# A change to a kernel

A Trainium2 kernel in raw Bass. Each change is traced through the code before it is run; then its result is given, and at the end why.

## The inputs

From the reference program:

~~~python
kernel_name = 'mk_macaron_d2_jaxref_r8_de8af8'
~~~

The reference program's inputs, by name, type and shape:

~~~text
L0_attn_xq: float32 [8, 512, 128]
L0_attn_time_mix_k: float32 [1, 1, 128]
L0_attn_time_mix_v: float32 [1, 1, 128]
L0_attn_time_mix_r: float32 [1, 1, 128]
L0_attn_time_mix_g: float32 [1, 1, 128]
L0_attn_time_decay: float32 [16]
L0_attn_time_faaaa: float32 [16]
L0_attn_W_r: float32 [128, 128]
L0_attn_W_k: float32 [128, 128]
L0_attn_W_v: float32 [128, 128]
L0_attn_W_g: float32 [128, 128]
L0_attn_W_o: float32 [128, 128]
L0_attn_ln_w: float32 [128]
L0_attn_ln_b: float32 [128]
L0_ffn_w_router: float32 [128, 8]
L0_ffn_w_gating: float32 [128, 8]
L0_ffn_w_gate: float32 [8, 128, 512]
L0_ffn_w_up: float32 [8, 128, 512]
L0_ffn_w_down: float32 [8, 512, 128]
L1_attn_w_qkv: float32 [3, 16, 8, 128]
L1_attn_w_o: float32 [128, 128]
L1_ffn_router_w: float32 [8, 128]
L1_ffn_router_b: float32 [8]
L1_ffn_expert_w: float32 [8, 128, 128]
L1_ffn_expert_b: float32 [8, 128]
~~~

## The kernel

This version passes the check below. Parts that the changes do not touch are left out, as marked.

~~~python
from contextlib import ExitStack
import concourse.bass as bass
import numpy as np
from concourse import mybir
F32 = mybir.dt.float32
F16 = mybir.dt.float16
BF16 = mybir.dt.bfloat16
ALU = mybir.AluOpType
ACT = mybir.ActivationFunctionType
AX_X = mybir.AxisListType.X
ds = bass.ds
P = 128
# ... lines 13 to 24 left out
NB, S, C = 8, 512, 128
SUB = S // P
NS = NB * SUB
E, F = 8, 512
# ... lines 29 to 35 left out
CHUNKS = E * FC
AHEAD = 3
HSLOTS = 4
LEAD = 2 * SUB
# ... lines 40 to 57 left out
def build(nc, x, ffn_router, ffn_w, lin, col, bias, con, half, big, out):
    with ExitStack() as ctx:
        def sb(name, cols, dt=F32):
            return ctx.enter_context(nc.sbuf_tensor(name, [P, cols], dt))
        def sem(name):
            return ctx.enter_context(nc.semaphore(name))
# ... lines 64 to 66 left out
        x_tok = sb("x_tok", NS * C)
# ... lines 68 to 161 left out
        e_prob = [carve(SUB) for _ in range(2)]
        e_out = [carve(S, F16) for _ in range(2)]
        e_pick = carve(S)
# ... lines 165 to 205 left out
        def stack_tile(t, odd, g, rows=slice(0, P), a=0, n=S):
# ... lines 207 to 210 left out
        def sub(t, s, n=1):
            return t[:, ds(s * P, n * P)]
# ... lines 213 to 221 left out
        def xseq(t, b, before=0):
# ... lines 223 to 229 left out
        s_x = [sem(n) for n in ("x_loaded_first", "x_loaded_second", "x_loaded_rest")]
        s_fr = sem("ffn_router_loaded")
        s_con1, s_con = sem("first_consts_loaded"), sem("other_consts_loaded")
        s_lin = sem("other_weights_loaded")
        s_wraw = [sem(f"ffn_w_loaded{q}") for q in range(2)]
        s_pool_const = sem("pool_consts_set")
        s_bz = sem("bias_rows_cleared")
        s_frhi, s_frlo, s_whi, s_wlo = sem("router_hi"), sem("router_lo"), sem("ffn_w_hi"), sem("ffn_w_lo")
        s_bn, s_mv, s_var, s_rstd, s_xn, s_xT, s_xhi, s_xlo = [sem(n) for n in (
            "bn_stats_done", "mean_var_done", "var_ready", "rstd_ready", "x_norm_ready", "xT_in_psum",
            "x_hi_ready", "x_lo_ready")]
        s_lg, s_lgs, s_exp, s_cw, s_cwin = [sem(n) for n in (
            "logits_in_psum", "logits_shifted", "logits_exp", "cw_ready", "cw_in_use")]
        s_rstep = sem("routing_step")
        ROUTE_STEPS = 8
        s_g, s_u, s_s, s_h, s_hhi, s_vlo, s_plo, s_hfree = [sem(n) for n in (
            "gate_in_psum", "up_in_psum", "gate_act_ready", "h_ready", "h_hi_ready", "h_lo_ready_by_vector",
            "h_lo_ready_by_pool", "h_slot_free")]
        s_acc = sem("expert_added")
        s_ewhi, s_ewlo, s_bhi, s_blo = [sem(n) for n in ("e_w_hi", "e_w_lo", "bias_hi", "bias_lo")]
        s_elg, s_esh, s_eexp, s_erec, s_eprob, s_enot, s_eoutp, s_eout = [sem(n) for n in (
            "e_logits_in_psum", "e_logits_shifted", "e_exp", "e_sum_inverse", "e_prob_ready", "e_not_chosen",
            "e_not_chosen_transposed", "e_not_chosen_rows")]
        s_erows_in, s_erows = sem("e_rows_loaded"), sem("e_rows_set")
        s_xres = sem("e_xT_residual_in_psum")
        s_estep = sem("e_routing_step")
        E_STEPS = 4
        s_ey, s_epick, s_ez, s_eadd = [sem(n) for n in ("e_experts_in_psum", "e_expert_picked", "e_weighted", "e_added")]
        s_st = sem("stored")
        plan, seen = [], dict(F=0, E=0, R=0, M=0)
        for i, kind in enumerate(PHASES):
            plan.append(dict(i=i, kind=kind, n0=i * NS, use=seen[kind], next=PHASES[i + 1:i + 2]))
            seen[kind] += 1
        def splits(f, b):
            return f == 0 and isinstance(b, int) and b == 0
        def next_weights(ph, b):
            return bool(ph["next"]) and isinstance(b, int) and b == NB - 2
# ... lines 267 to 278 left out
        def begin(eng, i):
            if i == 0:
                return
            before = plan[i - 1]
            if before["kind"] == "F":
                eng.wait_ge(s_acc, (before["use"] + 1) * NB * E)
            if before["kind"] == "E":
                eng.wait_ge(s_eadd, (before["use"] + 1) * NS + LEAD)
            if before["kind"] == "R":
                eng.wait_ge(s_rout, NB + 1)
            if before["kind"] == "M":
                eng.wait_ge(s_mout, NB)
        s_rset, s_rexp, s_rwhi, s_rwlo = sem("rwkv_setup"), sem("rwkv_exps"), sem("rwkv_w_hi"), sem("rwkv_w_lo")
        s_rp, s_rhi, s_rlo, s_rdec, s_kp, s_khi, s_klo = [sem(n) for n in (
            "r_in_psum", "r_hi_ready", "r_lo_ready", "r_decay_ready", "k_in_psum", "k_hi_ready", "k_lo_ready")]
        s_y8, s_ysq, s_gvarp, s_gvar, s_grstd, s_gp, s_sg, s_gwide, s_grb, s_yn, s_yg, s_yghi, s_yglo, s_rop, s_rout = [
            sem(n) for n in ("gn_centred", "gn_squares", "gn_var_in_psum", "gn_var_ready",
                             "gn_rstd_ready", "g_in_psum", "silu_g_ready", "gn_rstd_repeated", "gn_rstd_in_psum", "gn_normed",
                             "y_gated", "y_hi_ready", "y_lo_ready", "rwkv_out_in_psum", "rwkv_added")]
        s_kv, s_kw, s_vbyh, s_stp, s_stm, s_state, s_av = [sem(n) for n in (
            "kv_in_psum", "k_weighted", "v_by_head", "state_in_psum", "state_masked", "state_ready", "att_used")]
        s_rrest, s_krest = sem("r_rest_in_psum"), sem("k_rest_in_psum")
        s_rstk = [sem(f"r_stack_loaded{g}") for g in range(NG)]
        s_krstk = [sem(f"k_stack_loaded{g}") for g in range(NG)]
        s_rzero, s_vcen = sem("rwkv_zeros_set"), sem("value_weights_centred")
        s_attp, s_attw = sem("att_in_psum"), sem("att_weighted")
        s_mset, s_mwhi, s_mwlo = sem("attention_setup"), sem("attention_w_hi"), sem("attention_w_lo")
        s_mqp, s_mqhi, s_mqlo, s_mkp, s_mkhi, s_mklo, s_mvp, s_mv_in = [sem(n) for n in (
            "mq_in_psum", "mq_hi_ready", "mq_lo_ready", "mk_in_psum", "mk_hi_ready", "mk_lo_ready", "mv_in_psum", "mv_ready")]
        s_yTp, s_yohi, s_yolo, s_mop, s_mout = [sem(n) for n in (
            "my_transposed", "my_hi_ready", "my_lo_ready", "attention_out_in_psum", "attention_added")]
        s_mqst = [sem(f"mq_stack_loaded{g}") for g in range(NG)]
        s_mkst = [sem(f"mk_stack_loaded{g}") for g in range(NG)]
        s_mmax = [sem(f"max_row_loaded{g}") for g in range(NG)]
        s_mTp, s_mTc, s_yraw, s_ytp, s_drec, s_ytok = [
            sem(n) for n in ("max_transposed", "max_copied", "weighted_values_copied", "weighted_values_transposed",
                             "denominator_rec", "attention_normed")]
        s_p1, s_p1used = sem("scores_by_query_in_psum"), sem("scores_by_query_used")
        s_p2, s_p2exp = sem("scores_by_key_in_psum"), sem("probs_ready")
        s_pmask, s_pvq = sem("probs_masked"), sem("probs_used")
        block = ctx.enter_context(nc.Block())
        PIECES = [[(0, 0)], [(1, 0)], [(2, 0), (3, 2 * P)]]
        TILES = [(i, r, pieces) for i, pieces in enumerate(PIECES) for r in range(HG)]
# ... lines 322 to 327 stand in the diff
            return by(parts[g * GC:(g + 1) * GC, :], PARTS)
        SCORED, USED = KT * NG, 2 * SUB
        @block.sync
        def _(sp):
            def load_x(b):
                sp.dma_start(x_tok[:, b * S:(b + 1) * S], x[:, b * S:(b + 1) * S]).then_inc(s_x[min(b, 2)], 16)
            con_first, half_first = CON["head_mean"][0], HALF["ones"][0]
            load_x(0)
            sp.dma_start(con_sb[:, 0:con_first], con[:, 0:con_first]).then_inc(s_con1, 16)
            sp.dma_start(col_sb[:], col).then_inc(s_con1, 16)
            sp.dma_start(fr_raw[:], ffn_router).then_inc(s_fr, 16)
            sp.dma_start(half_sb[:, 0:half_first], half[:, 0:half_first]).then_inc(s_con1, 16)
            for e in range(E):
                if e >= 2:
                    sp.wait_ge(s_wlo, 3 * (e - 1))
                q = e % 2
                sp.dma_start(raw[:, 3 * F * q:3 * F * (q + 1)], ffn_w[e]).then_inc(s_wraw[q], 16)
# ... lines 345 to 349 left out
            sp.dma_start(con_sb[:, con_first:], con[:, con_first:]).then_inc(s_con, 16)
            sp.dma_start(half_sb[:, half_first:], half[:, half_first:HALF_LOADED]).then_inc(s_con, 16)
            sp.dma_start(big_sb[:], big).then_inc(s_con, 16)
            sp.wait_ge(s_wlo, 3 * E)
            sp.dma_start(raw[:, 0:LIN_N], lin).then_inc(s_lin, 16)
            sp.wait_ge(s_bz, 1)
            sp.dma_start(bias_raw[32:33, :], bias[0:1, :]).then_inc(s_lin, 16)
            sp.dma_start(bias_raw[64:65, :], bias[1:2, :]).then_inc(s_lin, 16)
            sp.wait_ge(s_lin, 48)
            def rwkv():
                sp.wait_ge(s_rzero, SUB + 3)
                def load(b, ready, parts, stack, done):
                    sp.wait_ge(ready, b + 1)
                    if b > 1:
                        sp.wait_ge(s_attp, SUB * (b - 1))
                    for g in range(NG):
                        sp.dma_start(stack_tile(stack, b % 2, g), stack_rows(parts, g)).then_inc(done[g], 16)
# ... lines 367 to 375 left out
            sp.dma_start(e_rows[0:E, :], half[0:E, EXPERT_ROWS:HALF_N]).then_inc(s_erows_in, 16)
            def attention():
                sp.wait_ge(s_mset, 2)
                def q_load(b, g):
                    sp.wait_ge(s_mqlo, b + 1)
                    if b > 1:
                        sp.wait_ge(s_p2, SCORED + KT * (NG * (b - 2) + g + 1))
                    sp.dma_start(q_stack[b % 2][g], stack_rows(q_parts, g)).then_inc(s_mqst[g], 16)
                def k_load(b, g):
                    sp.wait_ge(s_mklo, b + 1)
                    if b > 1:
                        sp.wait_ge(s_p2, SCORED + KT * (NG * (b - 2) + g + 1))
                    sp.dma_start(k_stack[b % 2][g], stack_rows(k_parts, g)).then_inc(s_mkst[g], 16)
                def max_rows(u):
                    b, g = u // NG, u % NG
                    sp.wait_ge(s_mTc, u + 1)
                    sp.dma_start(q_stack[b % 2][g][MAX_ROW:P:HR, :], max_row[0:HG * SUB, :]).then_inc(s_mmax[g], 16)
# ... lines 393 to 396 left out
                for b in range(NB):
# ... lines 398 to 408 left out
                    max_rows(u + 2)
                    max_rows(u + 3)
# ... lines 411 to 420 stand in the diff
                pool.wait_ge(s_var, n + SUB)
                pool.tensor_tensor(ln_rstd[:], ln_var[:], neg_half[:, 0:SUB], ALU.pow).then_inc(s_rstd, SUB)
# ... lines 423 to 430 left out
            def ffn(ph, start, rest):
                f, n0 = ph["use"], ph["n0"]
                r0, c0, q0 = f * NB, f * NB * CHUNKS, f * NB * E
                def exps(r, q):
                    pool.wait_ge(s_lgs, r + 1)
                    c = slice(q * 2 * E, (q + 1) * 2 * E)
                    pool.tensor_tensor(lg_exp[:, c], e_const[:], lg_shift[:, c], ALU.pow).then_inc(s_exp, 1)
# ... lines 438 to 451 left out
                def body(b, last):
                    c = c0 + b * CHUNKS
                    for k in range(CHUNKS):
                        if not (last and k + 2 >= CHUNKS):
                            h_low(c + k + 2, (k + 2) % CHUNKS, opens_late(f, b) and k + 2 < CHUNKS)
                        if opens_late(f, b):
                            rwkv(plan[ph["i"] - 1], k)
                        if not f and next_weights(ph, b) and k % 4 == 0 and 0 < k <= 4 * SUB:
                            pool.memset(v_by_head[k // 4 - 1], 0.0).then_inc(s_rzero, 1)
                        if not f and next_weights(ph, b) and k == 20:
                            for t in (r_parts, kr_parts):
                                pool.memset(t[:, (PARTS - 1) * S:PARTS * S], 0.0).then_inc(s_rzero, 1)
# ... lines 464 to 469 stand in the diff
                            clear_bias()
                        if k == 16 and f and next_weights(ph, b):
# ... lines 472 to 479 left out
            def moe(ph):
                n0, use = ph["n0"], ph["use"]
                t0 = use * NS
                def norm(bx):
                    n = n0 + SUB * bx
                    pool.wait_ge(s_rstd, n + SUB)
                    pool.wait_ge(s_xT, n)
                    for q in range(SUB):
                        ins = pool.tensor_scalar(x_norm[:, q * P:(q + 1) * P], sub(x_tok, SUB * (bx % NB) + q), ln_neg[:, q:q + 1],
                                                 ln_rstd[:, q:q + 1], ALU.add, ALU.mult)
                    ins.then_inc(s_xn, SUB)
                def add(b):
                    pool.wait_ge(s_ez, t0 + SUB * (b + 1) + SUB)
                    pool.tensor_tensor(seq(x_tok, b), seq(x_tok, b), e_z[b % 2], ALU.add).then_inc(s_eadd, SUB)
                if use == 0:
                    begin(pool, ph["i"])
                    pool.memset(q_parts[:, 3 * S:4 * S], 0.0).then_inc(s_mset, 1)
                    pool.memset(k_parts[:, 3 * S:4 * S], M_UP).then_inc(s_mset, 1)
                    for v in v_aug:
                        pool.memset(v, 0.0).then_inc(s_mset, 1)
                    pool.wait_ge(s_mset, 4)
# ... lines 501 to 515 stand in the diff
                    n = n0 + SUB * bx
                    pool.wait_ge(s_rstd, n + SUB)
                    pool.wait_ge(s_xT, n)
                    for q in range(SUB):
                        ins = pool.tensor_scalar(x_norm[:, q * P:(q + 1) * P], sub(x_tok, SUB * (bx % NB) + q), ln_neg[:, q:q + 1],
                                                 ln_rstd[:, q:q + 1], ALU.add, ALU.mult)
                    ins.then_inc(s_xn, SUB)
# ... lines 523 to 533 left out
                last = NB + 2 if ph["next"] else NB
# ... lines 535 to 546 left out
            def attention(ph, start, rest):
# ... lines 548 to 584 left out
        def _(act):
# ... lines 586 to 701 left out
            def moe(ph, start, rest):
                n0, use = ph["n0"], ph["use"]
                t0, b0 = use * NS, use * NB
                prep_at = (6, 5)[use]
                def exps(b):
                    act.wait_ge(s_esh, b + 1)
                    act.activation(e_exp, e_shift, ACT.Exp, scale=W_DOWN).then_inc(s_eexp, 1)
                def weights(b, odd):
                    act.wait_ge(s_erec, b + 1)
                    act.activation(e_prob[odd], e_rec, ACT.Copy, scale=0.5 * W_DOWN).then_inc(s_eprob, 1)
                def others(b, odd, at=4):
                    act.wait_ge(s_eoutp, b + 1)
                    if not isinstance(b, int) or b > 1:
                        act.wait_ge(s_ey, SUB * b - SUB)
                    act.activation(e_out[odd][0:E, :], bank(at)[0:E], ACT.Copy, scale=E_OUT).then_inc(s_eout, 1)
                def weigh(t, b, k, odd):
                    act.wait_ge(s_epick, t + 3)
                    act.wait_ge(s_eprob, b + 1)
                    act.wait_ge(s_eadd, SUB * b + SUB)
                    c = slice(k * P, (k + 1) * P)
                    act.activation(e_z[odd][:, c], e_pick[:, c], ACT.Copy, scale=e_prob[odd][:, k:k + 1]).then_inc(s_ez, 1)
                def prep_xlo(b, bx):
                    act.wait_ge(s_xres, b + 1)
                    act.activation(xseq(x_lo, bx), prep_psum(prep_at), ACT.Copy).then_inc(s_xlo, SUB)
# ... lines 726 to 729 left out
                if use and start:
# ... lines 731 to 739 left out
                    if what in range(SUB):
                        weigh(t0 + SUB * b + what, b0 + b, what, b % 2)
                if not rest:
                    return
                if use == 0:
                    begin(act, ph["i"])
                    others(b0, 0)
                def body(b, odd, prep, more):
# ... lines 748 to 755 stand in the diff
                        if k == 3 and more:
# ... lines 757 to 767 stand in the diff
                    body(0, 0, True, True)
                body(1, 1, True, True)
# ... lines 770 to 772 left out
                body(NB - 2, 0, ph["next"], True)
                body(NB - 1, 1, ph["next"], False)
            def rwkv(ph, early=None, late=None):
# ... lines 776 to 778 left out
                def high(b, at, ready, loaded, parts, done):
# ... lines 780 to 876 left out
            def attention(ph, start, rest):
# ... lines 878 to 893 left out
                def exps(u, g, t):
                    i, r, pieces = TILES[t]
                    w = TILE_W[i]
                    act.wait_ge(s_p2, SCORED + KT * u + t + 1)
                    act.wait_ge(s_pvq, SUB * u + pieces[-1][0] + 1)
                    act.activation(probs[g % 2][i][:, r * w:(r + 1) * w], bank(4 + t % 2, 0, w), ACT.Exp, scale=R_SCALE).then_inc(s_p2exp, 1)
# ... lines 900 to 922 left out
                    return
                begin(act, ph["i"])
# ... lines 925 to 938 stand in the diff
                    if before:
                        values(u - 1)
# ... lines 941 to 1001 left out
                    if prep:
                        prep_xT(n0 + SUB * b + LEAD, (b + 2) % NB, 7)
# ... lines 1004 to 1007 left out
                moe(nxt, (0, 0), False)
                moe(nxt, (0, 1), False)
# ... lines 1010 to 1017 stand in the diff
                    ffn(ph, (1, 2) if ph["i"] == 0 else (), True)
                elif ph["kind"] == "M":
                    attention(ph, 0, True)
# ... lines 1021 to 1025 left out
        def _(dve):
            def prep_bn(n, s):
                for q in range(SUB):
                    ins = dve.bn_stats(ln_stat[:, 6 * q:6 * q + 6], sub(x_tok, s + q))
                ins.then_inc(s_bn, SUB)
                dve.wait_ge(s_bn, n + SUB)
            def prep_aggr(n, negate=False):
                for q in range(SUB):
                    ins = dve.bn_aggr(ln_mv[:, 2 * q:2 * q + 2], ln_stat[:, 6 * q:6 * q + 6])
                ins.then_inc(s_mv, SUB)
                dve.wait_ge(s_mv, n + SUB)
                if negate:
                    dve.tensor_scalar(ln_neg[:], ln_mv[:, 0:2 * SUB:2], -1.0, None, ALU.mult)
                dve.tensor_scalar(ln_var[:], ln_mv[:, 1:2 * SUB:2], LN_EPS, None, ALU.add).then_inc(s_var, SUB)
            def prep_norm(n, s, parts=range(SUB)):
                if parts[0] == 0:
                    dve.wait_ge(s_rstd, n + SUB)
                    dve.wait_ge(s_xT, n)
                for q in parts:
                    ins = dve.tensor_scalar(x_norm[:, q * P:(q + 1) * P], sub(x_tok, s + q), ln_mv[:, 2 * q:2 * q + 1],
                                            ln_rstd[:, q:q + 1], ALU.subtract, ALU.mult)
                if parts[-1] == SUB - 1:
                    ins.then_inc(s_xn, SUB)
# ... lines 1049 to 1053 left out
            def ffn(ph, start, rest):
                f, n0 = ph["use"], ph["n0"]
                r0, c0, q0 = f * NB, f * NB * CHUNKS, f * NB * E
# ... lines 1057 to 1069 left out
                def exp_sums(r):
                    ex = lg_exp.rearrange("p (g s e) -> p g s e", g=SUB, s=2)
                    dve.wait_ge(s_exp, SUB * (r + 1))
                    dve.tensor_reduce(sm_sum, by(lg_exp, 2 * SUB), AX_X, ALU.add).then_inc(s_rstep, 1)
                    dve.tensor_tensor(by(cw_num, SUB), ex[:, :, 0], ex[:, :, 1], ALU.mult).then_inc(s_rstep, 1)
                def cw_sums(r):
# ... lines 1076 to 1078 left out
                    dve.tensor_reduce(cw_sum, by(cw_num, SUB), AX_X, ALU.add).then_inc(s_rstep, 1)
                def cw_divisor(r):
                    step(r, 6)
                    dve.tensor_tensor(cw_den, cw_sum, cw_eps, ALU.add).then_inc(s_rstep, 1)
# ... lines 1083 to 1106 left out
                def add_expert(q, e, b):
                    dve.wait_ge(s_hfree, HSLOTS + FC * (q + 1))
                    dve.wait_ge(s_acc, q)
                    for n in range(SUB):
                        x_sub = x_tok[:, ds(b * S + n * P, P)]
                        ins = dve.scalar_tensor_tensor(x_sub, bank(2 + e % 2, n * P, (n + 1) * P), cw[:, n * E + e:n * E + e + 1], x_sub,
                                                       ALU.mult, ALU.add)
                    ins.then_inc(s_acc, 1)
                def rwkv_rates():
# ... lines 1116 to 1119 left out
                    dve.tensor_scalar(mix_scale[:, 4:8], col_("mix"), -W_UP, W_UP, ALU.mult, ALU.add).then_inc(s_rset, 1)
# ... lines 1121 to 1129 left out
                def rwkv_weights(j, k):
                    if k == 0 and j == 0:
# ... lines 1132 to 1134 left out
                        dve.scalar_tensor_tensor(by(values, H), over(g_var[:, 0:H], H, K), -1.0 / K, by(values, H), ALU.mult, ALU.add).then_inc(s_vcen, 1)
# ... lines 1136 to 1208 left out
                def body(b, last):
# ... lines 1210 to 1213 left out
                    nx = n0 + SUB * b + LEAD
                    bx = (b + 2) % NB if static else b + 2
                    for k in range(CHUNKS):
# ... lines 1217 to 1237 left out
                        if prep and k == 6:
                            if static and b >= NB - 2:
                                dve.wait_ge(s_acc, q0 + E * (bx + 1))
                            prep_bn(nx, SUB * bx)
                        if prep and k == 7:
                            prep_aggr(nx)
                        if prep and k in (10, 11):
# ... lines 1245 to 1250 stand in the diff
                        if splits(f, b) and k % FC == 3 and k < FC * (E - 2):
                            split_weight(2 + k // FC, 2)
# ... lines 1253 to 1271 left out
            def moe(ph, start, rest):
                n0, use = ph["n0"], ph["use"]
                t0, b0 = use * NS, use * NB
                def step(b, k):
                    dve.wait_ge(s_estep, b * E_STEPS + k)
                def route(b):
# ... lines 1278 to 1281 left out
                def select(b):
# ... lines 1283 to 1289 left out
                def invert_sum(b):
                    dve.wait_ge(s_eexp, b + 1)
                    dve.tensor_reduce(e_sum, by(e_exp, SUB), AX_X, ALU.add).then_inc(s_estep, 1)
                    step(b, 4)
                    dve.wait_ge(s_eprob, b)
                    dve.reciprocal(e_rec, e_sum).then_inc(s_erec, 1)
                def pick_expert(t, k):
                    dve.wait_ge(s_ey, t + 1)
# ... lines 1298 to 1303 stand in the diff
                if use == 0 and start:
                    route(b0)
                    select(b0)
                    invert_sum(b0)
                if use and start:
                    b, what = start
                    if what == "route":
                        route(b0 + b)
                    if what == "select":
                        select(b0 + b)
                    if what == "invert":
                        invert_sum(b0 + b)
                    if what == "spread":
                        prep_bn(n0 + SUB * b, SUB * b)
                    if what == "statistics":
                        statistics(b)
                    if what in range(SUB):
                        pick_expert(t0 + SUB * b + what, what)
                if not rest:
# ... lines 1323 to 1335 stand in the diff
                            if b + 3 >= NB:
                                dve.wait_ge(s_eadd, t0 + SUB * (b + 4 - NB) + LEAD)
                            if use:
                                dve.wait_ge(s_mout, b + 4)
# ... lines 1340 to 1346 stand in the diff
                        if k == 3 and more:
                            invert_sum(b0 + b + 1)
            def rwkv(ph, early=None, late=None):
# ... lines 1350 to 1361 left out
                def new_state(b, n, at=KV):
# ... lines 1363 to 1370 left out
                    dve.scalar_tensor_tensor(state[n + 1], state[n], w_chunk, st_new, ALU.mult, ALU.add).then_inc(s_state, 1)
                def weigh(u, n):
                    dve.wait_ge(s_attp, u + 1)
                    dve.wait_ge(s_av, u + 3)
                    dve.tensor_tensor(att[n % 2], psum[:, ATT * BANK:(ATT + HG) * BANK], w_intra, ALU.mult).then_inc(s_attw, 1)
                def variance(b):
                    dve.wait_ge(s_gvarp, b + 1)
                    at, a = gn_set(b)[7]
                    dve.tensor_scalar(gn_set(b)[4], bank(at, a, a + SUB * H), GN_EPS, None, ALU.add).then_inc(s_gvar, 1)
# ... lines 1380 to 1385 left out
                def gated(b):
# ... lines 1387 to 1389 left out
                    dve.scalar_tensor_tensor(y_g, y_n, col_("ln_b"), silu_g, ALU.add, ALU.mult).then_inc(s_yg, 1)
                def add(b):
                    dve.wait_ge(s_rop, b + 1)
                    dve.scalar_tensor_tensor(seq(x_tok, b), bank(gn_set(b)[6]), W_DOWN, seq(x_tok, b), ALU.mult, ALU.add).then_inc(s_rout, 1)
# ... lines 1394 to 1466 left out
            def attention(ph, start, rest):
# ... lines 1468 to 1474 left out
                def maxima(u, g, n):
                    if n == 0 and not (isinstance(u, int) and u < 2):
                        dve.wait_ge(s_mTp, u - 1)
                    dve.wait_ge(s_p1, QT * u + n + 1)
# ... lines 1479 to 1497 left out
                def add(b, at=7):
                    dve.wait_ge(s_mop, b + 2)
                    dve.scalar_tensor_tensor(seq(x_tok, b), bank(at), W_DOWN, seq(x_tok, b), ALU.mult, ALU.add).then_inc(s_mout, 1)
                if start:
                    q_low(0, 5)
# ... lines 1503 to 1513 stand in the diff
                    nx, bx = n0 + SUB * b + LEAD, (b + 2) % NB
                    if prep:
                        prep_bn(nx, SUB * bx)
# ... lines 1517 to 1572 left out
                    if prep:
                        prep_low(nx, bx, 7)
                for b in range(NB):
                    body(b)
                moe(nxt, (0, 1), False)
# ... lines 1578 to 1589 stand in the diff
            for ph in plan:
                if ph["kind"] == "F":
                    ffn(ph, (1, 3, 2) if ph["i"] == 0 else (), True)
                elif ph["kind"] == "M":
                    attention(ph, 0, True)
# ... lines 1595 to 1599 left out
        def _(pe):
# ... lines 1601 to 1606 left out
            def keep_warm(n, at):
                for _ in range(4 * n):
                    pe.matmul(bank(at, 0, P), ident16, ident16, start=True, stop=True)
# ... lines 1610 to 1613 left out
            def ffn(ph, start, rest):
                f, n0 = ph["use"], ph["n0"]
                r0, c0, q0 = f * NB, f * NB * CHUNKS, f * NB * E
                def logits(r, b):
# ... lines 1618 to 1676 left out
                def body(b, last):
                    c, q = c0 + b * CHUNKS, q0 + b * E
                    static = isinstance(b, int)
                    for k in range(CHUNKS):
# ... lines 1681 to 1697 left out
                        if k % FC == 0 and not (static and b == 0 and f == 0 and k < 2 * FC):
                            pe.wait_ge(s_acc, q + k // FC - 1)
# ... lines 1700 to 1712 left out
            def moe(ph, start, rest):
                n0, use = ph["n0"], ph["use"]
                t0, b0 = use * NS, use * NB
# ... lines 1716 to 1720 left out
                def logits(b, s, n):
# ... lines 1722 to 1729 left out
                def products(t, s, k, halves=range(2)):
                    pe.wait_ge(s_epick, t + 1)
                    for half_of in halves:
                        a = half_of * BANK
                        three(bank(2 * (k % 2) + half_of), parts(s), ecols(a, a + BANK), True, False)
                def bias_and_others(b, k, odd):
                    if k == 0:
                        pe.wait_ge(s_eout, b + 1)
                    for half_of in range(2):
                        a = half_of * BANK
                        ins = pe.matmul(bank(2 * (k % 2) + half_of), e_out[odd][:, k * P:(k + 1) * P], bias_w[:, a:a + BANK], start=False, stop=True)
                    ins.then_inc(s_ey, 1)
                def others(b, at=4):
                    pe.wait_ge(s_enot, b + 1)
                    pe.wait_ge(s_eout, b)
                    for k in range(SUB):
                        ins = pe.matmul(bank(at, k * P, (k + 1) * P)[0:E], e_not[:, k * E:(k + 1) * E], ident16, start=True, stop=True)
                    ins.then_inc(s_eoutp, 1)
# ... lines 1748 to 1754 left out
                def residual(n, bx):
                    pe.wait_ge(s_xhi, n + SUB)
                    pe.matmul(prep_psum(prep_at), e_minus, xseq(x_hi, bx), start=False, stop=True, skip_group_check=True).then_inc(s_xres, 1)
# ... lines 1758 to 1762 left out
                if use and start:
# ... lines 1764 to 1770 left out
                    if what in range(2 * SUB):
                        k = what // 2
                        if k < 2:
                            pe.wait_ge(s_p1used, QT * UNITS + 1 + k)
                        products(t0 + SUB * b + k, SUB * b + k, k, (what % 2,))
                    if what in ("bias 0", "bias 1", "bias 2", "bias 3"):
                        bias_and_others(b0 + b, int(what[-1]), b % 2)
# ... lines 1778 to 1802 stand in the diff
                        if k == 3 and more:
# ... lines 1804 to 1811 stand in the diff
                with pe.Fori(1, NB // 2 - 1) as pair:
                    for odd in range(2):
                        body(2 * pair + odd, odd, False, True, True)
                body(NB - 2, 0, False, ph["next"], True)
                body(NB - 1, 1, False, ph["next"], False)
            pe.sem_inc(s_hfree, HSLOTS)
            pe.sem_inc(s_epick, 2)
            pe.sem_inc(s_ez, SUB)
            pe.sem_inc(s_eadd, LEAD)
            for s in (s_rout, s_mop):
                pe.sem_inc(s, 1)
            def rwkv(ph, early=None, late=None):
# ... lines 1824 to 2005 left out
                pe.wait_ge(s_xlo, plan[ph["i"] + 1]["n0"] + LEAD)
                ffn(plan[ph["i"] + 1], (2,), False)
                g_proj(NB - 1)
            def attention(ph, start, rest):
# ... lines 2010 to 2023 left out
                def v_proj(b):
                    pe.wait_ge(s_mTc, NG * (b - 1) + 3 if b else 1)
                    for n in range(SUB):
                        ins = three(bank(7, n * P, (n + 1) * P), [xchunk(t, b, n, 0) for t in (x_hi, x_lo)], wv)
                    ins.then_inc(s_mvp, 1)
                def max_rows(b, g):
                    u = NG * b + g
                    if g == 0 and b > 1:
                        pe.wait_ge(s_mout, b - 1)
                    if g == 1 and b == 0:
                        pe.wait_ge(s_mv_in, 1)
                    if g == 1 and b > 0:
                        pe.wait_ge(s_xlo, n0 + SUB * b + LEAD)
                    if g == 2 and b < NB - 1:
                        pe.wait_ge(s_mklo, b + 2)
                    if g == 3 and b < NB - 1:
                        pe.wait_ge(s_mv_in, b + 2)
                    if (g > 1 and b == NB - 1) or (g == 0 and b == 1):
                        pe.wait_ge(s_mTc, u)
                    if g == 3 and b == NB - 1:
                        pe.wait_ge(s_esh, NB + 1)
                    pe.wait_ge(s_p1used, QT * (u + 1) + 2)
                    pe.transpose(bank(7, 0, P)[0:HG * SUB], neg_max[g % 2], ident).then_inc(s_mTp, 1)
                def head(r):
                    return slice(r * HR, (r + 1) * HR)
                def by_key(u, b, g, t, odd):
                    i, r, pieces = TILES[t]
                    if t == 0:
                        pe.wait_ge(s_mmax[g], 16 * (b + 1))
                    pe.wait_ge(s_p2exp, KT * u + t + 1)
                    for j, at in pieces:
                        ins = pe.matmul(bank(4 + t % 2, at, at + S - j * P), k_stack[odd][g][head(r), j * P:(j + 1) * P], q_stack[odd][g][head(r), j * P:S],
                                        start=True, stop=True)
                    ins.then_inc(s_p2, 1)
                def by_query(u, g, n, odd):
                    first, pieces = query_tile(n)
                    if n == 0:
                        pe.wait_ge(s_mqst[g], 16 * (u // NG + 1))
                        pe.wait_ge(s_mkst[g], 16 * (u // NG + 1))
                    pe.wait_ge(s_p1used, QT * u + n + 1)
                    for m, (i, at) in enumerate(pieces):
                        for x in range(2):
                            rows = head(first + x)
                            pe.matmul(bank(2 * (n % 2) + x, at, at + (i + 1) * P), q_stack[odd][g][rows, i * P:(i + 1) * P], k_stack[odd][g][rows, 0:(i + 1) * P],
                                      start=m == 0, stop=False, skip_group_check=True)
                def causal(u, n):
                    for i, at in query_tile(n)[1]:
                        for x in range(2):
                            ins = pe.matmul(bank(2 * (n % 2) + x, at + i * P, at + (i + 1) * P), ident_b, keys_after,
                                            start=False, stop=True, skip_group_check=True)
                    ins.then_inc(s_p1, 1)
# ... lines 2075 to 2108 left out
                if start == 1:
                    for c, n in ((s_p1used, 2), (s_p2exp, 2), (s_p2, SCORED), (s_pvq, USED)):
                        pe.sem_inc(c, n)
# ... lines 2112 to 2119 stand in the diff
                    out_proj(NB - 1, 6)
# ... lines 2121 to 2152 stand in the diff
                    by_key(u, b, 0, 4, odd)
                    if before:
                        weighted_values(u - 1, b - 1, 3, 1 - odd, 3)
                    by_key(u, b, 0, 5, odd)
                    by_query(u + 2, 2, 2, odd)
                    causal(u + 2, 2)
                    by_query(u + 2, 2, 3, odd)
# ... lines 2160 to 2278 left out
                    if more:
                        causal(u + 5, 2)
                        max_rows(b + 1, 0)
                    else:
                        moe(nxt, (0, 1), False)
                        pe.wait_ge(s_mout, NB - 1)
                        moe(nxt, (0, "others"), False)
                    by_key(u + 3, b, 3, 6, odd)
                    if more:
# ... lines 2288 to 2295 stand in the diff
                        by_query(u + 5, 1, 4, 1 - odd)
                    by_key(u + 3, b, 3, 9, odd)
# ... lines 2298 to 2303 stand in the diff
                    if more:
                        by_query(u + 5, 1, 5, 1 - odd)
                    by_key(u + 3, b, 3, 10, odd)
                    by_key(u + 3, b, 3, 11, odd)
                    if more:
                        causal(u + 5, 5)
# ... lines 2310 to 2312 left out
                moe(nxt, (0, "bias 1"), False)
                for j in range(2):
                    weighted_values(UNITS - 1, NB - 1, NG - 1, 1, j)
# ... lines 2316 to 2324 stand in the diff
                transpose_values(UNITS - 1)
                pe.wait_ge(s_p2exp, KT * UNITS + 2)
                moe(nxt, (2, "turn x"), False)
                moe(nxt, (1, "others"), False)
            for ph in plan:
# ... lines 2330 to 2364 left out
    after = np.where(c[None, :] > c[:, None], NEG_BIG, 0.0)
    big = np.concatenate([np.eye(P), after, after.T], axis=1)
    return (np.concatenate([con[n] for n in CON], axis=1), np.concatenate([half[n] for n in HALF], axis=1), big.astype(mybir.dt.np(BF16)))
def lay_out(v):
# ... lines 2369 to 2380 left out
    bias = np.concatenate([v["L1_ffn_expert_b"].reshape(E * C), v["L1_ffn_router_b"]])
    return dict(x=x, ffn_router=np.concatenate([v["L0_ffn_w_router"], v["L0_ffn_w_gating"]], axis=1),
                ffn_w=np.concatenate([v["L0_ffn_w_gate"], v["L0_ffn_w_up"], down], axis=2),
                lin=np.concatenate([lin[n] for n in LIN], axis=1), col=np.concatenate([col[n] for n in COL], axis=1),
                bias=np.stack([bias, bias]), con=con, half=half, big=big)
# ... lines 2386 to 2397 left out
~~~

## The check

Each version is built for the chip and then run in the instruction-level simulator with its race detector on. The run must end, and the outputs must be finite and agree with the reference within bounds. A version can fail by a data race, a semaphore race, a deadlock, NaN or inf, wrong values, a read of memory that it has not written, or a refusal by the build. The simulator fills memory that was never written with NaN and refuses most reads of bytes that still belong to an earlier tile. The race detector takes semaphore waits and drains, with what follows from them, as order. Queue order serves between TensorE's matmuls and transposes, except in the row-tile case below; on another engine it does not order a compute instruction's write after an earlier compute instruction's read, whatever the distance. It also counts as data races, when nothing orders them, two engines on one PSUM bank and 32-partition quadrant, reads included; two matmuls from different row tiles of one tiling mode into one bank and quadrant; and two Pool instructions in which different Q7 cores both read or both write the same 16 partitions, the cores being counted from each operand's start partition. A wait on an engine's compute instruction covers its earlier compute instructions. Most reads of SBUF or PSUM bytes last written under another tensor's name are refused, padding included.

## Change 1, to the kernel above

~~~diff
--- before.py
+++ after.py
@@ -322,6 +322,7 @@
         KT = len(TILES)
         UNITS = NB * NG
         QT = 6
+        OPENED = 4
         def query_tile(n):
             return (2, 0)[n % 2], ([(3, 0)], [(2, 0), (0, 3 * P)], [(1, 0)])[n // 2]
         def stack_rows(parts, g):
@@ -411,10 +412,13 @@
                     if more:
                         max_rows(u + 4)
             attention()
-            for b in range(NB):
+            for b in range(NB - 1):
                 sp.wait_ge(s_eadd, plan[-1]["use"] * NS + SUB * (b + 1) + LEAD)
                 sp.dma_start(out[:, b * S:(b + 1) * S], x_tok[:, b * S:(b + 1) * S]).then_inc(s_st, 16)
-            sp.wait_ge(s_st, 16 * NB)
+            for s in range(SUB * (NB - 1), NS):
+                sp.wait_ge(s_eadd, plan[-1]["use"] * NS + s + 1 + LEAD)
+                sp.dma_start(out[:, s * P:(s + 1) * P], sub(x_tok, s)).then_inc(s_st, 16)
+            sp.wait_ge(s_st, 16 * (NB - 1 + SUB))
         @block.gpsimd
         def _(pool):
             def prep_rstd(n):
@@ -464,6 +468,8 @@
                             pool.tensor_scalar(minus, ident16, -W_UP, None, ALU.mult).then_inc(s_rzero, 1)
                         if k == 9 and (not isinstance(b, int) or b < NB - 2 or ph["next"]):
                             prep_rstd(n0 + SUB * b + LEAD)
+                        if k == 22 and last and ph["next"] == ("E",):
+                            prep_rstd(n0 + SUB * b + LEAD + SUB)
                         if k in (7, 11, 15, 19) and not last:
                             exps(r0 + b + 1, k // 4 - 1)
                         if k == 24 and splits(f, b):
@@ -501,15 +507,17 @@
                     for v in v_aug:
                         pool.memset(by(v, SUB * H)[:, :, K:2 * K], 1.0).then_inc(s_mset, 1)
                 last = NB + 2 if ph["next"] else NB
-                prep_rstd(n0 + LEAD)
-                norm(2)
+                if use:
+                    prep_rstd(n0 + LEAD)
+                    norm(2)
                 for b in range(NB):
                     if b:
                         add(b - 1)
                     if b + 3 < last:
                         prep_rstd(n0 + SUB * (b + 3))
                         norm(b + 3)
-                add(NB - 1)
+                if use == 0:
+                    add(NB - 1)
             def rwkv(ph, late=None):
                 n0 = ph["n0"]
                 def norm(bx):
@@ -748,8 +756,8 @@
                     bx = (b + 2) % NB if isinstance(b, int) else b + 2
                     for k in range(SUB):
                         if use and isinstance(b, int) and b == 1 and k == 0:
+                            prep_xlo(b0, LEAD // SUB)
                             attention(plan[ph["i"] - 1], 3, False)
-                            prep_xlo(b0, LEAD // SUB)
                             weights(b0 + 1, 1)
                         if k == 2 and prep:
                             prep_xT(n0 + SUB * b + LEAD, bx, prep_at)
@@ -757,11 +765,12 @@
                             others(b0 + b + 1, 1 - odd)
                         if k == 3 and prep:
                             prep_xlo(b0 + b, bx)
-                        weigh(t0 + SUB * b + k, b0 + b, k, odd)
+                        if k == 0 and not more and ph["next"] == ("M",):
+                            attention(plan[ph["i"] + 1], 1, False)
+                        if more or use == 0:
+                            weigh(t0 + SUB * b + k, b0 + b, k, odd)
                         if k == 0 and more:
                             exps(b0 + b + 1)
-                        if k == 1 and not more and ph["next"] == ("M",):
-                            attention(plan[ph["i"] + 1], 1, False)
                     if more:
                         weights(b0 + b + 1, 1 - odd)
                 if use == 0:
@@ -925,14 +934,14 @@
                 nxt = plan[ph["i"] + 1]
                 act.wait_ge(s_mset, 6)
                 max_copy(0, None)
+                for t in range(OPENED):
+                    exps(0, 0, t)
                 v_copy(0, 0)
                 def body(b):
                     odd, u, before, more = b % 2, NG * b, b > 0, b < NB - 1
                     prep = b < NB - 2 or ph["next"]
-                    exps(u, 0, 0)
-                    exps(u, 0, 1)
-                    exps(u, 0, 2)
-                    exps(u, 0, 3)
+                    for t in range(0 if before else OPENED, 4):
+                        exps(u, 0, t)
                     exps(u, 0, 4)
                     max_copy(u + 1, (b, 1))
                     exps(u, 0, 5)
@@ -1010,8 +1019,8 @@
                 values(UNITS - 1)
                 moe(nxt, (0, 2), False)
                 moe(nxt, (1, "exps"), False)
+                moe(nxt, (2, "x high"), False)
                 moe(nxt, (0, 3), False)
-                moe(nxt, (2, "x high"), False)
                 moe(nxt, (1, "others"), False)
             for ph in plan:
                 if ph["kind"] == "F":
@@ -1245,6 +1254,14 @@
                             prep_norm(nx, SUB * bx, range(2 * (k - 10), 2 * (k - 10) + 2))
                         if prep and k == 18:
                             prep_low(nx, bx, 4)
+                        if last and ph["next"] == ("E",):
+                            if k == 20:
+                                dve.wait_ge(s_acc, q0 + E * (LEAD // SUB + 1))
+                                prep_bn(nx + SUB, LEAD)
+                            if k == 21:
+                                prep_aggr(nx + SUB)
+                            if k in (24, 25):
+                                prep_norm(nx + SUB, LEAD, range(2 * (k - 24), 2 * (k - 24) + 2))
                         if splits(f, b) and k % FC == 0 and k < FC * (E - 2):
                             split_weight(2 + k // FC, 0)
                             split_weight(2 + k // FC, 1)
@@ -1298,6 +1315,11 @@
                     dve.wait_ge(s_ez, t + 1)
                     experts = psum[:, 2 * (k % 2) * BANK:2 * (k % 2 + 1) * BANK]
                     dve.tensor_reduce(e_pick[:, k * P:(k + 1) * P], experts.rearrange("p (e c) -> p c e", e=E), AX_X, ALU.max).then_inc(s_epick, 1)
+                def add_picked(b, k):
+                    dve.wait_ge(s_epick, t0 + SUB * b + k + 3)
+                    dve.wait_ge(s_eprob, b0 + b + 1)
+                    x_sub = sub(x_tok, SUB * b + k)
+                    dve.scalar_tensor_tensor(x_sub, e_pick[:, k * P:(k + 1) * P], e_prob[b % 2][:, k:k + 1], x_sub, ALU.mult, ALU.add).then_inc(s_eadd, 1)
                 def statistics(bx):
                     dve.wait_ge(s_xn, n0 + SUB * bx)
                     prep_aggr(n0 + SUB * bx, True)
@@ -1323,13 +1345,14 @@
                     return
                 if use == 0:
                     begin(dve, ph["i"])
-                    prep_bn(n0 + LEAD, LEAD)
-                    statistics(2)
                 last = NB + 2 if ph["next"] else NB
                 for b in range(use, NB):
                     more = b < NB - 1
                     for k in range(SUB):
-                        pick_expert(t0 + b * SUB + k, k)
+                        if not (use and b == 1 and k == 0):
+                            pick_expert(t0 + b * SUB + k, k)
+                        if use and not more:
+                            add_picked(b, k)
                         if k == 0 and more:
                             route(b0 + b + 1)
                         if k == 0 and b + 3 < last:
@@ -1340,7 +1363,7 @@
                             prep_bn(n0 + SUB * (b + 3), SUB * ((b + 3) % NB))
                         if k == 1 and more:
                             select(b0 + b + 1)
-                        if k == 1 and not more and ph["next"] == ("M",):
+                        if k == 0 and not more and ph["next"] == ("M",):
                             attention(plan[ph["i"] + 1], 1, False)
                         if k == 2 and b + 3 < last:
                             statistics(b + 3)
@@ -1503,11 +1526,11 @@
                     k_low(0, 4)
                 if not rest:
                     return
-                begin(dve, ph["i"])
                 nxt = plan[ph["i"] + 1]
                 for u in range(2):
                     for n in range(QT):
                         maxima(u, u, n)
+                begin(dve, ph["i"])
                 def body(b):
                     odd, u, before, more = b % 2, NG * b, b > 0, b < NB - 1
                     prep = b < NB - 2 or ph["next"]
@@ -1578,12 +1601,13 @@
                 moe(nxt, (2, "spread"), False)
                 moe(nxt, (2, "statistics"), False)
                 moe(nxt, (0, 2), False)
+                moe(nxt, (1, "route"), False)
+                moe(nxt, (1, "select"), False)
                 moe(nxt, (0, 3), False)
-                moe(nxt, (1, "route"), False)
                 normalise(UNITS - 1, NB - 1, NG - 1, 1)
-                moe(nxt, (1, "select"), False)
                 moe(nxt, (3, "spread"), False)
                 out_low(NB - 1, 6)
+                moe(nxt, (1, 0), False)
                 moe(nxt, (1, "invert"), False)
                 moe(nxt, (3, "statistics"), False)
                 add(NB - 1, 6)
@@ -1778,25 +1802,27 @@
                 if not rest:
                     return
                 if use == 0:
+                    others(b0)
+                    pe.wait_ge(s_acc, 2 * NB * E - 1)
+                    products(t0 + 1, 1, 1, (0,))
+                    bias_and_others(b0, 0, 0)
                     begin(pe, ph["i"])
-                    products(t0 + 1, 1, 1)
-                    others(b0)
-                    for k in range(2):
-                        bias_and_others(b0, k, 0)
+                    products(t0 + 1, 1, 1, (1,))
+                    bias_and_others(b0, 1, 0)
                 def body(b, odd, first, prep, more):
                     nx, sx = n0 + SUB * b + LEAD, SUB * b + LEAD
                     for k in range(SUB):
                         if not (first and k < 2):
                             products(t0 + b * SUB + k, b * SUB + k, k)
                             if use and isinstance(b, int) and b == 1 and k == 0:
+                                residual(n0 + LEAD, LEAD // SUB)
                                 attention(plan[ph["i"] - 1], 3, False)
-                                residual(n0 + LEAD, LEAD // SUB)
                             if use and isinstance(b, int) and b == 1 and k == 1:
                                 attention(plan[ph["i"] - 1], 4, False)
                             bias_and_others(b0 + b, k, odd)
                         if k == (1 if first else 0) and more:
                             logits(b0 + b + 1, sx - SUB, nx)
-                        if k == 1 and not more and ph["next"] == ("M",):
+                        if k == 0 and not more and ph["next"] == ("M",):
                             attention(plan[ph["i"] + 1], 1, False)
                         if k == 2 and prep:
                             turn(nx)
@@ -1804,8 +1830,6 @@
                             others(b0 + b + 1)
                         if k == 3 and prep:
                             residual(nx, (b + 2) % NB if isinstance(b, int) else b + 2)
-                        if k == 3 and not more and ph["next"] == ("M",):
-                            attention(plan[ph["i"] + 1], 2, False)
                 if use == 0:
                     body(0, 0, True, True, True)
                 body(1, 1, False, True, True)
@@ -2112,8 +2136,6 @@
                     pe.wait_ge(s_mwlo, 1)
                     q_proj(0, 5)
                     k_proj(0, 4)
-                if start == 2:
-                    keep_warm(4, 7)
                 if start == 3:
                     transpose_out(NB - 1, 1, 6)
                 if start == 4:
@@ -2121,32 +2143,48 @@
                 if not rest:
                     return
                 nxt = plan[ph["i"] + 1]
-                pe.wait_ge(s_epick, NS + 2)
+                for n in range(2):
+                    pe.wait_ge(s_epick, NS + 1 + n)
+                    by_query(0, 0, n, 0)
+                    causal(0, n)
                 pe.wait_ge(s_xlo, n0 + LEAD)
-                for u in range(2):
-                    for n in range(QT):
-                        by_query(u, u, n, 0)
-                        causal(u, n)
-                        keep_warm(1, 6)
-                        if u == 1 and n == 1:
-                            max_rows(0, 0)
-                        if u == 1 and n == 4:
-                            v_proj(0)
+                for n in range(2, QT):
+                    by_query(0, 0, n, 0)
+                    causal(0, n)
+                    keep_warm(1, 6)
+                by_query(1, 1, 0, 0)
+                causal(1, 0)
+                keep_warm(1, 6)
+                max_rows(0, 0)
+                for n in range(1, 4):
+                    by_query(1, 1, n, 0)
+                    causal(1, n)
+                    keep_warm(1, 6)
+                for t in range(2):
+                    by_key(0, 0, 0, t, 0)
+                by_query(1, 1, 4, 0)
+                causal(1, 4)
+                for t in range(2, OPENED):
+                    by_key(0, 0, 0, t, 0)
+                v_proj(0)
+                by_query(1, 1, 5, 0)
+                causal(1, 5)
                 def body(b):
                     odd, u, before, more = b % 2, NG * b, b > 0, b < NB - 1
                     prep = b < NB - 2 or ph["next"]
                     if before:
                         weighted_values(u - 1, b - 1, 3, 1 - odd, 0)
                     by_query(u + 2, 2, 0, odd)
-                    by_key(u, b, 0, 0, odd)
-                    by_key(u, b, 0, 1, odd)
                     if before:
+                        by_key(u, b, 0, 0, odd)
+                        by_key(u, b, 0, 1, odd)
                         weighted_values(u - 1, b - 1, 3, 1 - odd, 1)
                     causal(u + 2, 0)
                     max_rows(b, 1)
                     by_query(u + 2, 2, 1, odd)
-                    by_key(u, b, 0, 2, odd)
-                    by_key(u, b, 0, 3, odd)
+                    if before:
+                        by_key(u, b, 0, 2, odd)
+                        by_key(u, b, 0, 3, odd)
                     causal(u + 2, 1)
                     if before:
                         weighted_values(u - 1, b - 1, 3, 1 - odd, 2)
@@ -2288,8 +2326,6 @@
                         by_query(u + 5, 1, 3, 1 - odd)
                         causal(u + 5, 3)
                     by_key(u + 3, b, 3, 7, odd)
-                    if not more:
-                        moe(nxt, (0, "bias 0"), False)
                     transpose_values(u + 2)
                     by_key(u + 3, b, 3, 8, odd)
                     if more:
@@ -2298,6 +2334,7 @@
                     if more:
                         causal(u + 5, 4)
                     else:
+                        moe(nxt, (0, "bias 0"), False)
                         moe(nxt, (0, 2), False)
                     if prep:
                         prep_xT_of(b)
@@ -2316,9 +2353,9 @@
                 moe(nxt, (0, 4), False)
                 moe(nxt, (0, 5), False)
                 moe(nxt, (0, "bias 2"), False)
+                moe(nxt, (1, "logits"), False)
                 for j in range(2, SUB):
                     weighted_values(UNITS - 1, NB - 1, NG - 1, 1, j)
-                moe(nxt, (1, "logits"), False)
                 moe(nxt, (0, 6), False)
                 moe(nxt, (0, 7), False)
                 moe(nxt, (0, "bias 3"), False)
~~~

### Trace

1. Hunks in the diff's order.
   - Constant `OPENED = 4`.
   - SP: the stores of batches 0..6 stay whole, batch 7 is stored in four subtiles, and all wait on `s_eadd`; the final `s_st` target becomes 16*11.
   - Pool: `prep_rstd` is added at k = 22 of the last FFN body. In `moe`, `prep_rstd`/`norm(2)` run only for use 1 and `add(NB - 1)` only for use 0.
   - ScalarE `moe`: `prep_xlo` goes before `attention(..., 3)`, attention 1 moves to k = 0, and `weigh` is dropped for the last batch of use 1.
   - ScalarE attention: four `exps` precede `v_copy`; "x high" precedes (0, 3).
   - VectorE FFN: the norm of batch 2 at k = 20, 21, 24, 25.
   - VectorE `moe`: new `add_picked` with `s_eadd` +1; attention 1 at k = 0; first pick of batch 1 moved into attention.
   - VectorE attention: `begin` after the maxima; the tail is reordered.
   - PE: `moe` opening on banks 0-4, `residual` before attention 3, `keep_warm(4, 7)` removed, attention opening split, tail reordered.

2. Norm of batch 2 in the last FFN body. Here b = 7 and nx = n0+36, so nx+SUB = n0+40, the next phase's n0+8. The VectorE wait `q0 + E * 3` is 24 expert adds, which covers batches 0..2, so `x_tok` batch 2 is final. `prep_norm` waits for `s_rstd` and `s_xT`, and its `s_xn` increment replaces Pool's. `statistics(3)` waits `s_xn >= n0+12` before it rewrites `ln_mv`, and Pool's next `prep_rstd` waits on the later `s_var`. That line closes the reuse.

3. PE opening of the first `moe`. Can bank 2 still be read when `products(t0 + 1, 1, 1, (0,))` writes it? `add_expert` reads `bank(2 + e % 2)`; with `s_acc >= 127` only the final e = 7 is left, on bank 3. Half 1 (bank 3) follows `begin`, which waits 128. The earlier write of bank 4 by `others(b0)` follows `s_enot`; some of bank 4's other users in the FFN are left out, so nothing is concluded from them.

4. Attention 1 at k = 0 of batch 7. `k_proj(0, 4)` writes bank 4, which ScalarE's `others` read. PE issues it after `bias_and_others(b0+7, 0)`, which waits `s_eout >= b0+8`, so that read is done. VectorE and ScalarE move to k = 0 too, and neither then waits for a later PE product.

5. Attention opening. `s_epick` starts at 2, so `NS+1` means 31 picks: (7, 2) on banks 0/1 is done, and `by_query` n = 0 uses banks 0/1. n = 1 waits NS+2, all 32 picks, and uses banks 2/3. PE then runs `by_key` t = 0..3 before `v_proj`; ScalarE runs `max_copy`, `exps` 0..3, `v_copy`. The body skips t = 0..3 for b = 0 on both engines, so counts agree. `max_rows(0, 1)` waits `s_mv_in >= 1`, given after `v_copy`, which needs only `v_proj` already issued. No cycle.

6. Attention tail. VectorE's `moe(nxt, (1, 0))` waits `s_ey >= t0+5` before `add(NB - 1, 6)`. Could PE need that add first? PE's body(1), k = 0 issues products, `residual`, attention 3, then `bias_and_others`, which needs `s_eout` for batch 1. That comes from ScalarE's (1, "others"), fed by `select(1)`, issued earlier on VectorE. `out_low` is also earlier. Attention 4 comes at k = 1, after the bias, so the add's `s_mop` wait can be met afterwards. The printed chain has no cycle.

7. `s_eadd` in the last phase: who increments it? For use 1, t0 = NS = 32. PE set LEAD = 8 at the start and use 0 gave 32, so the phase starts at 40. Pool's `add(b)` for b = 0..6 gives +4 each. VectorE's `add_picked(7, k)` gives +1 each, on a different engine.

8. SP's waits are NS + 4(b+1) + 8: b = 5 waits 64, b = 6 waits 68, then 69..72. Pool alone reaches 64 after `add(5)` and 68 after `add(6)`. Must `add(6)` precede VectorE's increments?
   - `add_picked(7, 0)` waits `s_epick >= t0+31`, its own pick, and `s_eprob >= b0+8`, from ScalarE's `weights(7)`, issued after `weigh` of batch 6.
   - `weigh` of batch 6 waits `s_eadd >= 4*14+4 = 60`, so `add(0..4)` are done (40+20 = 60). It does not need `add(5)` or `add(6)`.
   - `pick_expert(7, 3)` waits `s_ez >= t0+32`. Pool's `add(6)` waits the same `s_ez >= t0+32`. Neither waits for the other.
   - The removed `weigh` of batch 7 had waited `s_eadd >= 64`, so the old route from `add(5)` into batch 7 is gone too.

9. Run by hand with Pool slow: after `add(5)` the value is 64. VectorE's four increments give 65, 66, 67, 68. SP's wait for 68 passes, and its DMA reads `x_tok` batch 6 while Pool's `add(6)` has not written it. Similarly, from 60 four VectorE increments meet the wait for 64 before `add(5)`. The later waits are sound: 69 cannot be reached without all seven Pool adds (24+4 = 28 is short of 29).

10. Does anything else order them? SP's preceding waits use the same semaphore. Pool's `norm(7)` follows only `add(3)`, so `s_xn` carries no order with `add(5)` or `add(6)`. The Trainium skill's overview says the engines run in parallel and synchronise only through semaphores. The new operands are legal: `add_picked` has SBUF tensors and a [P,1] scalar, and its `x_tok` subtiles 28..31 are disjoint from Pool's add of batch 6.

11. Weighing: the `s_eadd` fault is structural. The waits for 64 and 68 can be met by Pool's or VectorE's increments, which nothing orders. The same gap leaves the store of batch 6 unordered against `add(6)`, which a data-race report could name instead; but the ambiguous wait is the cause and holds on any schedule. The forecast is a semaphore race on `s_eadd` at the end of the last phase.

Verdict before the run: it fails with a semaphore race (chance of passing: 10 in 100).

### Result

The version failed with a semaphore race.

~~~text
SemaphoreRace: DVE (I-10560) increments semaphore 157:e_added from 71 to 72 and is not ordered after SP (I-434)'s wait for it >= 64, which can be met by Pool (I-1672) (incremented it to 64) and also by this update: on hardware the wait may pass after either.
~~~

## Trying a fix

Steps 8 and 9 found it: SP (I-434)'s wait for 64 is batch 5's store, Pool (I-1672) is `add(5)`, and DVE (I-10560), 71 to 72, is `add_picked(7, 3)`. VectorE's first increment must follow Pool's `add(6)`, which protects 68 too.

~~~diff
--- before.py
+++ after.py
@@ -1317,4 +1317,6 @@
                     dve.tensor_reduce(e_pick[:, k * P:(k + 1) * P], experts.rearrange("p (e c) -> p c e", e=E), AX_X, ALU.max).then_inc(s_epick, 1)
                 def add_picked(b, k):
+                    if k == 0:
+                        dve.wait_ge(s_eadd, t0 + SUB * b + LEAD)
                     dve.wait_ge(s_epick, t0 + SUB * b + k + 3)
                     dve.wait_ge(s_eprob, b0 + b + 1)
~~~

The new wait is for 32 + 28 + 8 = 68, which only Pool's seven adds can reach, so all four VectorE increments follow those that SP's waits for 64 and 68 count. No cycle shows: `add(6)` needs only the weighing of batch 6, whose picks VectorE has already issued. Left-out lines and another fault hidden behind this one remain the risk, a moderate one. Chance of passing: 85 in 100.

The patched version passed the check.

The run confirms that the wait for 68 clears the message and that nothing behind it fails the check; the patched version was not run on a chip. It cures the fault, at the cost of the overlap between VectorE's first add of batch 7 and Pool's `add(6)`. That VectorE's first increment "must follow" `add(6)` is too strict: above 40, 20 + 3 falls short of the 24 that the wait for 64 needs and 24 + 3 of the 28 that the wait for 68 needs, so by the counts it is the fourth increment that has to follow `add(6)`. A semaphore of VectorE's own, which SP waits for as well, would also keep the counts apart.

## Why change 1 failed

The deciding rule lies behind the message: a wait is a race when an increment ordered neither after it nor after the increments that it counts could also meet it. In the passing kernel Pool made all of the last phase's printed increments, `add(NB - 1)` included, in one order. The output on a chip could be wrong: engines synchronise only through semaphores, so SP could store batch 5 or 6 before Pool's add.

The trace in hindsight. The forecast was right. Steps 7 to 9 decided it; step 9 gives the case that the message names after the one for 68. The result settles the ordering question for the wait for 64; the wait for 68 falls under the same rule, but the message does not name it. Nor does it show the wrong order happening: in this run it was Pool that brought the count to 64. Step 11's second fault, the store of batch 6 against `add(6)`, is absent from the patched version, where 68 needs all seven Pool adds. Step 3's bank 4 remark was left open on unprinted lines, and steps 4 and 5 lean partly on unprinted attention helpers such as `v_copy`.

To carry over. When a change moves some of a semaphore's increments to another engine, check for every wait on it whether the new increments, together with only some of the old ones, could reach its value before all the increments that it is meant to count have come.
